# A change to a kernel

A Trainium2 kernel in raw Bass. Each change is traced through the code before it is run; then its result is given, and at the end why.

## The inputs

From the reference program:

~~~python
kernel_name = 'mk_conv_attn_hybrid_d2_conv_nhwc768_r4_7c8586'
~~~

The reference program's inputs, by name, type and shape:

~~~text
x: float32 [16, 16, 16, 192]
L0_conv_W1: float32 [192, 192]
L0_conv_b1: float32 [192]
L1_attn_ln_w: float32 [192]
L1_attn_ln_b: float32 [192]
L1_attn_W_hidden: float32 [768, 192]
L1_attn_b_hidden: float32 [768]
L1_attn_W_qk: float32 [32, 192]
L1_attn_b_qk: float32 [32]
L1_attn_gamma: float32 [2, 32]
L1_attn_beta: float32 [2, 32]
L1_attn_W_out: float32 [192, 384]
L1_attn_b_out: float32 [192]
L1_ffn_Wr: float32 [8, 192]
L1_ffn_Wi: float32 [8, 768, 192]
L1_ffn_bi: float32 [8, 768]
L1_ffn_Wo: float32 [8, 192, 768]
L1_ffn_bo: float32 [8, 192]
~~~

## The kernel

This version passes the check below. Parts that the changes do not touch are left out, as marked.

~~~python
from contextlib import ExitStack
import numpy as np
import concourse.bass as bass
from concourse import mybir
IMAGES, SIDE, D = 16, 16, 192
TOKENS = IMAGES * SIDE * SIDE
SEQ = SIDE * SIDE
P = 128
HALVES = SEQ // P
GROUPS = 32
GC = D // GROUPS
BLOCK = 3
# ... lines 13 to 17 left out
HID = 2 * D
QK = 32
EXPERTS, FF = 8, 768
FCHUNKS = FF // P
KA = P
KB = D - P
BIAS_HI, BIAS_LO = KB, 96
KBB = BIAS_LO + 1
VR = HID + EXPERTS
SLICE = VR + HID
OUT_W = D + EXPERTS
assert 2 * KB == P and BIAS_LO > BIAS_HI
REGION = TOKENS + P
SPARE = EXPERTS * REGION
# ... lines 32 to 46 left out
SCALED = IMAGES - 4
# ... lines 48 to 54 left out
CONST_AT, CONST_W = {}, 0
# ... lines 56 to 61 left out
        lo, _ = CONST_AT[name]
# ... lines 63 to 101 left out
def wait(eng, sem, value):
    if isinstance(value, int) and value <= 0:
        return
    eng.wait_ge(sem, value)
def wait_alone(eng, sem, value, held):
    eng.wait_ge(held, 16)
    eng.wait_ge(sem, value)
class Chain:
    def __init__(self, eng, sem):
        self.eng, self.sem, self.count, self.extra = eng, sem, 0, 0
# ... lines 112 to 114 left out
    def wait(self):
        self.eng.wait_ge(self.sem, self.count + self.extra)
# ... lines 117 to 119 left out
def pipeline(eng, step, first, last, ahead, behind, unroll=1, parity=False, chain=None, per=0, upto=None, skip=0):
# ... lines 121 to 124 left out
    lo, hi = behind + 1 + skip, (n if upto is None else upto) - ahead
# ... lines 126 to 140 left out
def build(nc, x, consts, w1, b1, ln_w, ln_b, w_hid, w_qk, b_hid, b_qk, b_i, gamma, beta, w_out, w_out_t, b_out, b_col, w_r,
# ... lines 142 to 144 left out
    ds = bass.ds
    lists = nc.dram_tensor("lists", (SPARE + TWO, ROW), f32, kind="Internal").ap()
    ctx = ExitStack()
    with ctx:
        def sb(name, shape, dt=f32):
            return ctx.enter_context(nc.sbuf_tensor(name, shape, dt))
        def sem(name):
            return ctx.enter_context(nc.semaphore(name))
        const = sb("const", [P, CONST_W])
        def K(name, rows=P):
            lo, hi = CONST_AT[name]
            return const[0:rows, lo:hi]
        w_o_sb = sb("w_o_sb", [P, EXPERTS, FCHUNKS, D])
        X = sb("X", [P, IMAGES * HALVES, D])
# ... lines 159 to 173 left out
        mixed = conv_only[0:FCH, NKC * D:(NKC + NFC) * D].rearrange("p (k c) -> p k c", c=D)
        stats = sb("stats", [P, HALVES, 6])
        mom = sb("mom", [P, HALVES, 2])
        w_qk_sb = sb("w_qk_sb", [P, 2, QK])
        w_qk_hi = sb("w_qk_hi", [P, 2, QK], f32r)
# ... lines 179 to 189 stand in the diff
        ln_neg = sb("ln_neg", [P, IMAGES * HALVES])
        ln_work = sb("ln_work", [P, IMAGES * HALVES])
        n_scale = sb("n_scale", [P, IMAGES * HALVES])
        n_bias = sb("n_bias", [P, IMAGES * HALVES])
        r_scale = sb("r_scale", [P, IMAGES * HALVES])
        r_bias = sb("r_bias", [P, IMAGES * HALVES])
# ... lines 196 to 199 left out
        nB_bias = sb("nB_bias", [KBB, SEQ], f32r)
        zT, qT, kT = (xc[0:QK, :, :, :].rearrange("p a t c -> p (a t c)")[:, n * SEQ:(n + 1) * SEQ] for n in range(3))
        hT = sb("hT", [P, 2, FCHUNKS, TWO])
        in_hT = hT[:, :, :, :].rearrange("p b f n -> p (b f n)")
        v_sb = in_hT[:, 0:HALVES * HID].rearrange("p (t c) -> p t c", c=HID)
# ... lines 205 to 211 left out
        u_scale = sb("u_scale", [P, HALVES])
        u_bias = sb("u_bias", [P, HALVES])
# ... lines 214 to 220 stand in the diff
        row_b = sb("row_b", [P, HALVES, ROW])
        before_bf = sb("before_bf", [P, P], bf16)
# ... lines 223 to 262 left out
        def late_buffer(width, rows=P):
            at = late_at[0]
            late_at[0] += width
            assert late_at[0] <= LATE * 2 * FF
            return late[0:rows, at:at + width]
        hid_in = late_buffer(2 * SLICE).rearrange("p (k f) -> p k f", k=2)
        b_hi = late_buffer(SLICE, KBB)
# ... lines 270 to 275 stand in the diff
        b_o_sb = sb("b_o_sb", [P, EXPERTS, D])
# ... lines 277 to 285 left out
        ps = ctx.enter_context(nc.psum_tensor("ps", [P, 8, 512], f32))
# ... lines 287 to 291 left out
        ps_z = ps[0:QK, 1, 0:SEQ]
        ps_sim = ps[:, 1, :].rearrange("p (t n) -> p t n", t=HALVES)
        ps_v = ps[:, 2:4, 0:HID]
        ps_vr = ps[:, 2:4, 0:VR]
        ps_av = ps[:, 2:4, :].rearrange("p b (k n) -> p (b k) n", n=SEQ)[:, 0:HID // P, :]
        ps_gate = ps[:, 4:6, :].rearrange("p b (k n) -> p (b k) n", n=SEQ)[:, 0:HID // P, :]
        ps_out = ps[:, 6, 0:HALVES * OUT_W].rearrange("p (t c) -> p t c", c=OUT_W)
# ... lines 299 to 303 left out
        ps_sums = ps[:, 7, prep_at[2]:prep_at[3]].rearrange("p (n e) -> p n e", n=2)
# ... lines 305 to 308 left out
        ld_const, ld_rest, ld_w1, ld_attn, ld_exp = (sem(f"ld_{n}") for n in ("const", "rest", "w1", "attn", "exp"))
        ld_x = [sem(f"ld_x{n}") for n in range(len(X_GROUPS))]
        ld_hid, ld_prep, wide_done, prep_ps, prep_done = (
            sem(n) for n in ("ld_hid", "ld_prep", "wide_done", "prep_ps", "prep_done"))
# ... lines 313 to 317 left out
        ones_set = sem("ones_set")
# ... lines 319 to 324 left out
        mix_ps, mix_done, conv_ps, conv_read = (
            sem(n) for n in ("mix_ps", "mix_done", "conv_ps", "conv_read"))
        scales_done = sem("scales_done")
        normed_done, nT_ps, nT_done, z_ps, z_done, qk_done = (
# ... lines 329 to 337 stand in the diff
            sem(n) for n in ("in_row_done", "prefix_ps", "prefix_read", "diff_done", "tanh_done",
                             "slots_done"))
        ids_a_done, ids_b_done, scattered = sem("ids_a_done"), sem("ids_b_done"), sem("scattered")
        sum_done = sem("sum_done")
# ... lines 342 to 362 left out
        def absent(i, n=IMAGES):
            return isinstance(i, int) and not 0 <= i < n
        def under_conv(i):
            return isinstance(i, int) and i == 0
        def tiles(i):
            return ds(i * HALVES, HALVES)
# ... lines 369 to 372 left out
        def pad_lists(eng, experts, done):
            eng.wait_ge(ends_done, 1)
            for e in experts:
                at = eng.value_load(list_end[0:1, e:e + 1], min_val=e * REGION, max_val=e * REGION + TOKENS)
                eng.dma_start(lists[ds(at, P), :], pad_rows[:, :]).then_inc(done, 16)
        @block.sync
        def _(sp):
            split = CONST_AT["ones"][1]
            sp.dma_start(const[:, 0:split], consts[:, 0:split]).then_inc(ld_const, 16)
            first = 0
            for n, (group, images) in enumerate(zip(ld_x, X_GROUPS)):
                here = slice(first * HALVES, (first + images) * HALVES)
                sp.dma_start(X[:, here, :], x[:, here, :]).then_inc(group, 16)
# ... lines 386 to 388 left out
                if n == 2:
# ... lines 390 to 392 left out
                    sp.dma_start(w_qk_sb[:, :, :], w_qk).then_inc(ld_hid, 16)
# ... lines 394 to 406 stand in the diff
            for e in range(EXPERTS):
# ... lines 408 to 413 left out
            def store(i):
                wait_alone(sp, t2_done, i + 1, ld_const)
                sp.dma_start(ov[:, tiles(i), :], X[:, tiles(i), :]).then_inc(stored, 16)
# ... lines 417 to 421 left out
            def load_tile(j, odd):
                at = sp.value_load(tile_row[0:1, ds(j, 1)], min_val=0, max_val=SPARE)
                n = rows_of(j)
                sp.dma_start(slot_rows[:, odd, 0:n, 0:ROW],
                             lists[ds(at, n * P), :].rearrange("(p t) c -> p t c", t=n)).then_inc(rows_in[odd], 16)
            sp.wait_ge(tiles_done, 2)
            sp.wait_ge(scattered, 16 * 2 * HALVES * (IMAGES - 2))
# ... lines 429 to 431 left out
            def load_next(j, odd):
                wait_alone(sp, sT_ps, j - 1, ld_const)
# ... lines 434 to 440 left out
            sp.wait_ge(scattered, 16 * 2 * HALVES * IMAGES)
# ... lines 442 to 448 left out
        def _(pool):
            chain = Chain(pool, pool_self)
# ... lines 451 to 457 stand in the diff
            chain.link(pool.memset(ln_b_wide, 0.0))
# ... lines 459 to 465 stand in the diff
                    last = pool.tensor_scalar(b_wide[:, k, :], K("ones", KC), b_col_sb[:, k:k + 1], None, ALU.mult)
# ... lines 467 to 477 left out
                chain.link(pool.tensor_copy(before_bf[:, :], K("before")))
                pool.tensor_copy(ones_bf[:, :], K("ones")).then_inc(bf_set, 1)
                pool.wait_ge(bf_set, 1)
            def conv_step(i, odd):
                if isinstance(i, int) and i == IMAGES - 2:
                    set_up_lists()
                if not absent(i + 3):
                    wait(pool, xn_done, i + 2)
                    wait(pool, sq_done, i + 2)
                    wait_alone(pool, gmean_done, i + 4, ld_const)
                    pool.tensor_tensor(grouped(xc[:, 1 - odd, :, :]), grouped(X[:, tiles(i + 3), :]),
                                       over_channels(gmean[:, :]), ALU.subtract).then_inc(xc_done, 1)
                if isinstance(i, int) and i == 0:
                    widen()
                if not absent(i + 2):
                    wait_alone(pool, grs_done, i + 3, ld_const)
                    wait(pool, coef_ps, i + 2)
# ... lines 495 to 497 left out
            def attn_step(i):
                r = i - 1
                if not absent(r):
# ... lines 501 to 511 stand in the diff
                        ids = rows[:, :, ID:ID + 1].bitcast(i32)
                        pool.tensor_tensor(ids, ids, next_ids[:, :].unsqueeze(2), ALU.add).then_inc(ids_done, 1)
                    wait_alone(pool, row_a_done, r + 1, ld_const)
                    pool.tensor_copy(row_b[:, :, DATA:ROW], row_a[:, :, DATA:ROW]).then_inc(row_b_done, 1)
                    wait_alone(pool, ids_a_done, r + 1, ld_const)
                    pool.wait_ge(ids_b_done, r + 1)
                    pool.wait_ge(row_b_done, r + 1)
                    pool.wait_ge(weights_done, r + 1)
                    pool.wait_ge(slots_done, r + 1)
                    for c, rows in enumerate((row_a, row_b)):
                        for t in range(HALVES):
# ... lines 523 to 529 stand in the diff
            def add_rows(j, odd, nth):
                n = rows_of(j)
                pool.wait_ge(y_done[odd], nth)
                wait(pool, added, added_before(j))
                pool.tensor_tensor(y_id[:, odd, 0:n], y_row[:, odd, 0:n], no_offset[:, 0:n],
                                   ALU.add).then_inc(id_done[odd], 1)
                wait_alone(pool, id_done[odd], nth, ld_const)
# ... lines 537 to 548 left out
        def _(act):
            act.dma_start(w1_sb[0:KC, :, :], w1).then_inc(ld_w1, 16)
            act.dma_start(w1_sb[KC:KC + 1, NKC - 1, :], b1).then_inc(ld_w1, 16)
            def normalise(i):
                wait(act, nT_ps, i)
                act.wait_ge(scales_done, 1 if isinstance(i, int) and i <= 2 else 2)
                for t in range(HALVES):
                    at = ds(i * HALVES + t, 1)
                    for dst, src in ((slice(0, D), slice(0, D)), (slice(D, WIDE), slice(KA, D))):
                        last = act.activation(normed[:, t, dst].unsqueeze(1), X[:, at, src], ACT.Identity,
                                              bias=n_bias[:, at], scale=n_scale[:, at])
                last.then_inc(normed_done, 1)
            def weight_high_parts():
# ... lines 562 to 567 left out
                act.activation(w_hi[:, :, HID:VR], hid_in[:, :, HID:VR], ACT.Copy).then_inc(hi_done, 1)
            def bias_high_parts():
                act.wait_ge(parts_done, 1)
                act.wait_ge(prep_ps, 1)
                hi, lo = slice(BIAS_HI, BIAS_HI + 1), slice(BIAS_LO, BIAS_LO + 1)
# ... lines 573 to 578 stand in the diff
                hi, lo = slice(BIAS_HI, BIAS_HI + 1), slice(BIAS_LO, BIAS_LO + 1)
                act.activation(w_lo[hi, 1, VR:SLICE], ps_b_hid[hi, :], ACT.Copy)
                act.activation(b_hi[lo, VR:SLICE].bitcast(f32r), ps_b_hid[lo, :], ACT.Copy).then_inc(bias_hi_done, 1)
            def conv_step(i, odd):
                if not absent(i + 3):
                    act.wait_ge(xc_done, i + 4)
                    wait(act, gsq_in, i + 3)
# ... lines 586 to 595 left out
                if not absent(i + 1):
                    act.wait_ge(coef_ps, i + 2)
                    act.activation(coef[0:KC, :, :], ps_coef, ACT.Copy).then_inc(coef_done, 1)
                if isinstance(i, int) and i == 0:
                    weight_high_parts()
            pipeline(act, conv_step, **CONV)
# ... lines 602 to 616 stand in the diff
                    act.wait_ge(sim_done, i + 1)
                    act.activation(attnT[:, :, :], simT[:, :, :], ACT.Square).then_inc(attn_done, 1)
                if not absent(i):
                    act.wait_ge(gate_ps, i + 1)
                    act.activation(gateT[:, :, :], ps_gate, ACT.Silu).then_inc(gate_done, 1)
                if not absent(i + 1):
# ... lines 623 to 628 stand in the diff
                    act.activation(tanh_d[:, :], diff[:, :], ACT.Tanh, scale=0.5).then_inc(tanh_done, 1)
                    wait_alone(act, u_done, r + 1, ld_const)
                    for t in range(HALVES):
                        at = ds(r * HALVES + t, 1)
# ... lines 633 to 643 stand in the diff
            def moe_step(j, odd):
                if not absent(j + 1, MOE_TILES):
                    if isinstance(j, int) and j + 1 == FIRST_TILES:
                        act.wait_ge(tiles_done, 6)
                    e = act.value_load(tile_expert[0:1, ds(j + 1, 1)], min_val=0, max_val=EXPERTS - 1)
                    wait(act, h_ps, j * (FCHUNKS // 2))
                    for k in range(2):
                        here = slice(k * FF, (k + 1) * FF)
                        act.activation(we_hi[:, 1 - odd, here].unsqueeze(1), we_all[:, ds(e, 1), here],
                                       ACT.Copy).then_inc(we_hi_done, 1)
# ... lines 654 to 663 left out
                if not absent(j + 1, MOE_TILES):
# ... lines 665 to 667 left out
                    act.activation(sB[:, 0:n], ps_sT[:, 1, 0:n], ACT.Copy).then_inc(sT_hi_done, 1)
# ... lines 669 to 672 left out
        def _(dve):
# ... lines 674 to 692 left out
            def weight_low_parts():
# ... lines 694 to 701 left out
                dve.tensor_tensor(w_lo[:, :, HID:VR], hid_in[:, :, HID:VR], w_hi[:, :, HID:VR].bitcast(f32),
                                  ALU.subtract).then_inc(parts_done, 1)
            def bias_low_parts():
                dve.wait_ge(bias_hi_done, 1)
                dve.wait_ge(parts_done, 1)
                hi, lo = slice(BIAS_HI, BIAS_HI + 1), slice(BIAS_LO, BIAS_LO + 1)
                dve.tensor_tensor(w_lo[lo, 1, 0:HID], ps_b_hid[lo, :], b_hi[lo, 0:HID], ALU.subtract)
# ... lines 709 to 714 stand in the diff
            def gate_bias_low():
                dve.wait_ge(bias_hi_done, 2)
                lo = slice(BIAS_LO, BIAS_LO + 1)
                dve.tensor_tensor(w_lo[lo, 1, VR:SLICE], ps_b_hid[lo, :], b_hi[lo, VR:SLICE],
                                  ALU.subtract).then_inc(prep_done, 1)
            def low_parts(i):
                wait_alone(dve, nT_hi_done, i + 1, ld_const)
                dve.tensor_tensor(nA_lo[:, :], ps_nT[:, 0, :], nA_hi.bitcast(f32), ALU.subtract)
                dve.tensor_tensor(nB[KB:P, :], ps_nT[KB:P, 1, :], nB[KB:P, :].bitcast(f32),
                                  ALU.subtract).then_inc(nT_done, 1)
            def conv_step(i, odd):
                if not absent(i + 3):
                    dve.wait_ge(gsum_done, i + 4)
                    wait(dve, xc_done, i + 3)
# ... lines 729 to 731 left out
                if not absent(i - 1):
                    dve.wait_ge(conv_ps, i)
                    dve.tensor_tensor(X[:, tiles(i - 1), :], X[:, tiles(i - 1), :], ps_conv,
                                      ALU.add).then_inc(conv_read, 1)
                if not absent(i + 2):
# ... lines 737 to 739 left out
                    wait(dve, xn_done, i + 2)
# ... lines 741 to 793 left out
            def first_scales(lo, hi):
                mean, var, rs = moments[:, lo:hi, 0], moments[:, lo:hi, 1], rs1[:, lo:hi]
                v, neg, work = ln_var[:, lo:hi], ln_neg[:, lo:hi], ln_work[:, lo:hi]
                dve.tensor_scalar(neg, var, -0.5, -0.5 * LN_EPS, ALU.mult, ALU.add)
                chain.link(dve.tensor_scalar(v, var, LN_EPS, None, ALU.add))
                chain.link(rsqrt(rs, v, neg, work))
                chain.mark(dve.tensor_scalar(r_scale[:, lo:hi], rs, 1.0, None, ALU.add))
                chain.link(dve.tensor_tensor(a_scale[:, lo:hi], v, rs, ALU.mult))
                chain.link(dve.tensor_tensor(a_scale[:, lo:hi], a_scale[:, lo:hi], r_scale[:, lo:hi], ALU.mult))
                dve.scalar_tensor_tensor(r_bias[:, lo:hi], mean, -1.0, rs, ALU.mult, ALU.mult)
            def second_scales(lo, hi):
                mean, var, rs = moments[:, lo:hi, 0], moments[:, lo:hi, 1], rs1[:, lo:hi]
                v, neg, work = ln_var[:, lo:hi], ln_neg[:, lo:hi], ln_work[:, lo:hi]
                ns, nb = n_scale[:, lo:hi], n_bias[:, lo:hi]
                chain.link(dve.tensor_tensor(work, var, rs, ALU.mult))
                chain.link(dve.tensor_tensor(work, work, rs, ALU.mult))
                dve.tensor_scalar(neg, work, -0.5, -0.5 * LN_EPS, ALU.mult, ALU.add)
                chain.link(dve.tensor_scalar(v, work, LN_EPS, None, ALU.add))
                chain.link(dve.tensor_tensor(a_scale[:, lo:hi], a_scale[:, lo:hi], v, ALU.mult))
                chain.link(rsqrt(ns, v, neg, work))
                chain.link(dve.tensor_tensor(a_scale[:, lo:hi], a_scale[:, lo:hi], ns, ALU.mult))
                chain.link(dve.tensor_tensor(ns, ns, rs, ALU.mult))
                dve.scalar_tensor_tensor(nb, mean, -1.0, ns, ALU.mult, ALU.mult).then_inc(scales_done, 1)
            def conv_or_scales(i, odd):
# ... lines 818 to 822 left out
                if isinstance(i, int) and i == SCALED:
                    first_scales(0, SCALED * HALVES)
                if isinstance(i, int) and i == SCALED + 1:
                    second_scales(0, SCALED * HALVES)
# ... lines 827 to 838 stand in the diff
                own = logits[:, :, :].unsqueeze(3).broadcast_to(shape)
                dve.tensor_tensor(above[:, :, :, :], other, own, ALU.is_gt)
                chain.link(dve.tensor_tensor(equal[:, :, :, :], other, own, ALU.is_equal))
                lower = K("lower").rearrange("p (a b) -> p a b", b=EXPERTS).unsqueeze(1).broadcast_to(shape)
                chain.link(dve.tensor_tensor(equal[:, :, :, :], equal[:, :, :, :], lower, ALU.mult))
                chain.link(dve.tensor_tensor(above[:, :, :, :], above[:, :, :, :], equal[:, :, :, :], ALU.add))
                chain.link(dve.tensor_reduce(rank[:, :, :], above[:, :, :, :], AX.X, ALU.add))
# ... lines 846 to 848 left out
                chain.link(last)
# ... lines 850 to 855 stand in the diff
                chain.link(dve.tensor_tensor(picked[:, :, :], chosen[:, :, :], both, ALU.mult))
                chain.link(dve.tensor_reduce(top[:, :, :], picked[:, :, :].rearrange(
                    "p c (t e) -> p c t e", e=EXPERTS), AX.X, ALU.add))
                chain.mark(dve.tensor_tensor(diff[:, :], top[:, 0, :], top[:, 1, :], ALU.subtract))
# ... lines 860 to 864 left out
            def place(r):
                wait_alone(dve, prefix_read, r + 1, ld_const)
                wait(dve, scattered, r * (16 * 2 * HALVES))
# ... lines 868 to 870 left out
                with nc.allow_low_precision(reason="whole numbers below 2**24"):
                    dve.tensor_reduce(slots[:, :, :], picked[:, :, :].rearrange("p c (t e) -> p c t e", e=EXPERTS),
                                      AX.X, ALU.add).then_inc(slots_done, 1)
# ... lines 874 to 877 left out
                last.then_inc(weights_done, 1)
            def make_table(ends, firsts, rows_short, before, per, out_n):
                steps, at = ("tile_rows", "tile_at") if per == P else ("pair_rows", "pair_at")
# ... lines 881 to 897 left out
                dve.tensor_reduce(table[:, out_n, :], table_parts[:, :, :], AX.X, ALU.add).then_inc(table_in, 1)
# ... lines 899 to 903 left out
            def store_table(n, lo, hi, from_lo):
# ... lines 905 to 907 left out
                dve.tensor_scalar(tile_expert[:, lo:hi], ps_table[n][:, P + from_lo:P + from_lo + hi - lo],
                                  float(EXPERTS - 1), None, ALU.min).then_inc(tiles_done, 1)
                dve.wait_ge(tiles_done, 2 * n + 2)
            def first_table():
                make_table(list_earlier[:, :], K("list_base"), TWO - 1, 0, TWO, 0)
# ... lines 913 to 919 stand in the diff
                wait(dve, u_pow_done, r)
# ... lines 921 to 936 stand in the diff
                    last = dve.scalar_tensor_tensor(logits[:, t, :], r_sum, mean_left[:, t:t + 1], both_parts[:, t, :],
                                                    ALU.mult, ALU.add)
                chain.link(last)
            def scale_tokens(r):
                wait_alone(dve, u_pow_done, r + 1, ld_const)
                work = newton[:, 0:HALVES]
                chain.link(dve.tensor_tensor(work, u_neg[:, :], u_pow[:, :], ALU.mult))
                chain.link(dve.tensor_tensor(work, work, u_pow[:, :], ALU.mult))
                wait(dve, row_a_done, r)
                chain.link(dve.scalar_tensor_tensor(u_scale[:, :], work, 1.5, u_pow[:, :], ALU.add, ALU.mult))
                dve.scalar_tensor_tensor(u_bias[:, :], mom[:, :, 0], -1.0, u_scale[:, :],
                                         ALU.mult, ALU.mult).then_inc(u_done, 1)
                wait(dve, tanh_done, r)
                dve.tensor_tensor(diff[:, :], diff[:, :], u_scale[:, :], ALU.mult).then_inc(diff_done, 1)
            def attn_step(i):
                r = i - 1
                if not absent(r):
                    finish_tokens(r)
# ... lines 955 to 969 stand in the diff
                    dve.wait_ge(gate_done, i + 1)
                    for k, (lo, hi) in enumerate(((0, 2), (2, 3))):
                        dve.wait_ge(av_ps, 2 * i + 1 + k)
                        dve.tensor_tensor(gatedT[:, lo:hi, :], ps_av[:, lo:hi, :], gateT[:, lo:hi, :],
                                          ALU.mult).then_inc(gated_done, 1)
# ... lines 975 to 987 stand in the diff
            dve.tensor_copy(list_end[:, :], list_at[:, :]).then_inc(ends_done, 1)
            def moe_step(j, odd):
                if not absent(j + 1, MOE_TILES):
# ... lines 991 to 995 left out
                    for k in range(2):
                        here = slice(k * FF, (k + 1) * FF)
                        wait_alone(dve, we_hi_done, 2 * j + 3 + k, ld_const)
# ... lines 999 to 1001 left out
                if not absent(j + 1, MOE_TILES):
                    n = rows_of(j + 1)
                    wait_alone(dve, sT_hi_done, j + 2, ld_const)
                    dve.tensor_tensor(sA_lo[:, 0:n * P], ps_sT[:, 0, 0:n * P], sA_hi[:, 0:n * P].bitcast(f32),
                                      ALU.subtract)
                    dve.tensor_tensor(sB[KB:P, 0:n * P], ps_sT[KB:P, 1, 0:n * P], sB[KB:P, 0:n * P].bitcast(f32),
                                      ALU.subtract).then_inc(sT_done, 1)
                    dve.tensor_copy(meta[:, ds(j + 1, 1), 0:n, :],
                                    slot_rows[:, 1 - odd, 0:n, ID:WEIGHT + 1].bitcast(i32).unsqueeze(1)).then_inc(meta_done, 1)
# ... lines 1011 to 1014 left out
                if not absent(j - 1, MOE_TILES):
# ... lines 1016 to 1019 left out
                    wait(dve, added, added_before(p - 1))
# ... lines 1021 to 1033 left out
                    store_table(2, PAIRS, MOE_TILES, 0)
            pipeline(dve, moe_step, **MOE, skip=2)
# ... lines 1036 to 1042 stand in the diff
                pe.transpose(dst[:, 0, here], rows[:, 0:KA], K("ident"))
                return pe.transpose(dst[:, 1, here], rows[:, KA:WIDE], K("ident"))
# ... lines 1045 to 1050 left out
            def transpose_normed(i):
                pe.wait_ge(normed_done, i + 1)
# ... lines 1053 to 1056 left out
            def folded_bias(dst, source, bias):
                mm(dst, ln_b_wide[:, 0, :], source[:, 0, :], True, False)
                mm(dst, ln_b_wide[0:KB, 1, :], source[0:KB, 1, :], False, False)
                return mm(dst, K("bias_rows", 1), bias, False, True)
            def prepare_gate():
                pe.wait_ge(prep_done, 1)
                folded_bias(ps_b_hid, hid_in[:, :, VR:SLICE], b_hid_sb[:, VR:SLICE]).then_inc(prep_ps, 1)
# ... lines 1064 to 1070 stand in the diff
                    mm(ps_sums[:, 0, :], K("ones", KC), w_r_sb[:, k, :], k == 0, k == NKC - 1)
                for k in range(NKC):
                    mm(ps_sums[:, 1, :], b_wide[:, k, :], w_r_sb[:, k, :], k == 0, k == NKC - 1)
                for c in range(HID // P):
# ... lines 1075 to 1078 left out
            def conv_step(i, odd):
# ... lines 1080 to 1099 left out
                if not absent(i + 4):
                    pe.wait_ge(gsum_in, i + 5)
                    wait(pe, gmean_done, i + 4)
                    mm(ps_gsum, K("ones"), gsum[:, :]).then_inc(gsum_done, 1)
# ... lines 1104 to 1109 left out
                if not absent(i):
                    pe.wait_ge(mix_done, i + 1)
                    wait(pe, conv_read, i)
                    mm(ps_conv[:, 0, :], K("inv0a", FCH), mixed[:, 0, :], True, False)
                    mm(ps_conv[:, 0, :], K("inv0b", FCH), mixed[:, 1, :], False, True)
                    mm(ps_conv[:, 1, :], K("inv1b", FCH), mixed[:, 1, :], True, False)
                    mm(ps_conv[:, 1, :], K("inv1c", FCH), mixed[:, 2, :], False, True).then_inc(conv_ps, 1)
                if not absent(i + 3):
                    pe.wait_ge(gsq_in, i + 4)
# ... lines 1119 to 1125 stand in the diff
                wA, wB, wA_lo, wB_lo = hi[:, 0, columns], hi[:, 1, columns], lo[:, 0, columns], lo[0:KBB, 1, columns]
                pairs = ((wA, nA_hi[:, at]), (wA, nA_lo[:, at]), (wB, nB[:, at]), (wB_lo, nB_bias[:, at]),
                         (wA_lo, nA_hi[:, at]))
                for n, (w, x_part) in enumerate(pairs):
# ... lines 1130 to 1132 left out
            def z_product(i):
                pe.wait_ge(nT_done, i + 1)
                pe.wait_ge(nB_bias_done, i + 1)
                products(ps_z, w_qk_hi, w_qk_lo, slice(0, QK), False).then_inc(z_ps, 1)
# ... lines 1137 to 1142 left out
            def attn_step(i):
# ... lines 1144 to 1148 left out
                if not absent(i):
                    pe.wait_ge(qk_done, i + 1)
                    for t in range(HALVES):
                        last = mm(ps_sim[:, t, :], kT[:, t * P:(t + 1) * P], qT[:, :])
                    last.then_inc(sim_ps, 1)
                if not absent(i):
                    gates(0)
                    gates(1)
                    gates(2).then_inc(gate_ps, 1)
                if not absent(i + 1) and not under_conv(i + 1):
# ... lines 1159 to 1165 stand in the diff
                    attend(2).then_inc(av_ps, 1)
                if not absent(r):
                    pe.wait_ge(in_row_done, r + 1)
                    wait(pe, prefix_read, r)
                    mm(ps_rows_before, before_bf[:, :], in_row[:, :])
                    mm(ps_rows_all, ones_bf[:, :], in_row[:, :]).then_inc(prefix_ps, 1)
                if not absent(i + 1):
# ... lines 1173 to 1183 stand in the diff
            pipeline(pe, attn_step, **ATTN)
            pe.wait_ge(tiles_done, 2)
            def moe_step(j, odd):
                if not absent(j, MOE_TILES):
# ... lines 1188 to 1191 left out
                    for f in range(FCHUNKS):
                        if f == 3 and not absent(j - 1, MOE_TILES):
                            e = pe.value_load(tile_expert[0:1, ds(j - 1, 1)], min_val=0, max_val=EXPERTS - 1)
                        if f % 2 == 0:
                            wait(pe, h_done, (j - 1) * (FCHUNKS // 2) + f // 2 + 1)
# ... lines 1197 to 1228 left out
def kernel(x, L0_conv_W1, L0_conv_b1, L1_attn_ln_w, L1_attn_ln_b, L1_attn_W_hidden, L1_attn_b_hidden,
# ... lines 1230 to 1253 left out
    arrays = {
        "x": np.ascontiguousarray(np.asarray(x).reshape(ROWS_P, P, D).swapaxes(0, 1)), "consts": shape_constants(),
        "w1": packed(L0_conv_W1, KC), "b1": np.asarray(L0_conv_b1).reshape(1, D),
        "ln_w": columns(L1_attn_ln_w), "ln_b": columns(L1_attn_ln_b),
        "w_hid": w_hid, "w_qk": w_qk, "b_hid": b_hid,
        "b_qk": np.asarray(L1_attn_b_qk).reshape(1, -1), "b_i": np.ascontiguousarray(b_i.T),
# ... lines 1260 to 1266 stand in the diff
    }
    nc = bacc.Bacc("TRN2", target_bir_lowering=False, num_devices=1)
# ... lines 1269 to 1276 left out
~~~

## The check

Each version is built for the chip and then run in the instruction-level simulator with its race detector on. The run must end, and the outputs must be finite and agree with the reference within bounds. A version can fail by a data race, a semaphore race, a deadlock, NaN or inf, wrong values, a read of memory that it has not written, or a refusal by the build. The simulator fills memory that was never written with NaN and refuses most reads of bytes that still belong to an earlier tile.

## Change 1, to the kernel above

~~~diff
--- before.py
+++ after.py
@@ -179,11 +179,12 @@
         w_qk_lo = sb("w_qk_lo", [P, 2, QK], f32r)
         w_out_sb = sb("w_out_sb", [P, HID // P, OUT_W])
         sums = sb("sums", [P, 2, EXPERTS])
-        r_sum, r_bias_out = sums[:, 0, :], sums[:, 1, :]
+        r_sum = sums[:, 0, :]
+        out_bias = sb("out_bias", [KBB, OUT_W], f32r)
+        bias_select = sb("bias_select", [KBB, P], f32r)
         a_scale = sb("a_scale", [P, IMAGES * HALVES])
         ln_sb = sb("ln_sb", [P, 2, 2])
         gb_sb = sb("gb_sb", [QK, 4])
-        b_out_sb = sb("b_out_sb", [P, D])
         w_r_sb = sb("w_r_sb", [KC, NKC, EXPERTS])
         rs1 = sb("rs1", [P, IMAGES * HALVES])
         ln_var = sb("ln_var", [P, IMAGES * HALVES])
@@ -214,7 +215,7 @@
         u_pow = sb("u_pow", [P, HALVES])
         minus_half = sb("minus_half", [P, HALVES])
         next_ids = sb("next_ids", [P, HALVES], i32)
-        from_base = sb("from_base", [P, HALVES, EXPERTS])
+        base_r = sb("base_r", [P, HALVES, EXPERTS])
         both_parts = sb("both_parts", [P, HALVES, EXPERTS])
         mean_left = sb("mean_left", [P, HALVES])
         row_a = sb("row_a", [P, HALVES, ROW])
@@ -270,6 +271,7 @@
         b_hid_sb, b_qk_sb, b_qk_hi = late_buffer(SLICE, 1), late_buffer(QK, 1), late_buffer(QK, KBB)
         w_out_t_sb = late_buffer(NKC * HID, KC).rearrange("p (k f) -> p k f", k=NKC)
         b_col_sb = late_buffer(NKC, KC)
+        out_b, out_b_hi = (sb(n, [KBB, OUT_W]) for n in ("out_b", "out_b_hi"))
         b_wide = late_buffer(NKC * P, KC).rearrange("p (k n) -> p k n", k=NKC)
         ln_b_wide = late_buffer(2 * KBB).rearrange("p (k n) -> p k n", k=2)
         b_i_sb = sb("b_i_sb", [P, EXPERTS * FCHUNKS])
@@ -329,9 +331,9 @@
             sem(n) for n in ("normed_done", "nT_ps", "nT_done", "z_ps", "z_done", "qk_done"))
         v_ps, v_done, sim_ps, sim_done, attn_done, gate_ps, gate_done = (
             sem(n) for n in ("v_ps", "v_done", "sim_ps", "sim_done", "attn_done", "gate_ps", "gate_done"))
-        av_ps, gated_done, out_ps, base_done, t2_done = (
-            sem(n) for n in ("av_ps", "gated_done", "out_ps", "base_done", "t2_done"))
-        weights_done, l1_done, out_read = sem("weights_done"), sem("l1_done"), sem("out_read")
+        av_ps, gated_done, out_ps, t2_done = (
+            sem(n) for n in ("av_ps", "gated_done", "out_ps", "t2_done"))
+        weights_done, out_read = sem("weights_done"), sem("out_read")
         u_var_done, u_pow_done, u_done = sem("u_var_done"), sem("u_pow_done"), sem("u_done")
         row_a_done, row_b_done = sem("row_a_done"), sem("row_b_done")
         in_row_done, prefix_ps, prefix_read, diff_done, tanh_done, slots_done = (
@@ -394,13 +396,14 @@
                     sp.dma_start(w_r_sb[:, :, :], w_r).then_inc(ld_prep, 16)
                     sp.dma_start(w_out_t_sb, w_out_t).then_inc(ld_prep, 16)
                     sp.dma_start(b_col_sb, b_col).then_inc(ld_prep, 16)
+                    for row in (BIAS_HI, BIAS_LO):
+                        sp.dma_start(out_b[row:row + 1, 0:D], b_out).then_inc(ld_prep, 16)
                     sp.dma_start(b_hid_sb, b_hid).then_inc(ld_prep, 16)
                     sp.dma_start(b_qk_sb, b_qk).then_inc(ld_prep, 16)
                     sp.dma_start(w_out_sb[:, :, 0:D], w_out).then_inc(ld_prep, 16)
             sp.dma_start(b_i_sb[:, :], b_i).then_inc(ld_attn, 16)
             sp.dma_start(gb_sb[:, 0:2], gamma).then_inc(ld_attn, 16)
             sp.dma_start(gb_sb[:, 2:4], beta).then_inc(ld_attn, 16)
-            sp.dma_start(b_out_sb[:, :], b_out.partition_broadcast(P)).then_inc(ld_attn, 16)
             sp.dma_start(b_o_sb[:, :, :], b_o.partition_broadcast(P)).then_inc(ld_attn, 16)
             for e in range(EXPERTS - LATE):
                 sp.dma_start(we_all[:, e, :], w_i[:, e, :]).then_inc(ld_wi, 16)
@@ -451,7 +454,11 @@
             last_rows = ((coef[KC:KC + 1, NKC - 1, :], 1.0),
                          (nB_bias[KB:KBB - 1, :].bitcast(f32), 0.0),
                          (nB_bias[BIAS_HI:BIAS_HI + 1, :].bitcast(f32), 1.0),
-                         (nB_bias[BIAS_LO:BIAS_LO + 1, :].bitcast(f32), 1.0))
+                         (nB_bias[BIAS_LO:BIAS_LO + 1, :].bitcast(f32), 1.0),
+                         (out_bias[0:KBB - 1, :].bitcast(f32), 0.0),
+                         (bias_select[0:KBB - 1, :].bitcast(f32), 0.0),
+                         (bias_select[BIAS_HI:BIAS_HI + 1, :].bitcast(f32), 1.0),
+                         (bias_select[BIAS_LO:BIAS_LO + 1, :].bitcast(f32), 1.0))
             for n, (dst, value) in enumerate(last_rows):
                 pool.memset(dst, value).then_inc(ones_set, 1)
                 pool.wait_ge(ones_set, n + 1)
@@ -459,7 +466,7 @@
             pool.wait_ge(ld_const, 16)
             def widen():
                 pool.wait_ge(ld_hid, 16 * 4)
-                pool.wait_ge(ld_prep, 16 * 6)
+                pool.wait_ge(ld_prep, 16 * 8)
                 for row in (BIAS_HI, BIAS_LO):
                     pool.tensor_copy(ln_b_wide[:, :, row:row + 1], ln_sb[:, 1, :].unsqueeze(2))
                 for k in range(NKC):
@@ -501,11 +508,6 @@
                     wait_alone(pool, u_var_done, r + 1, ld_const)
                     wait(pool, u_done, r)
                     pool.tensor_tensor(u_pow[:, :], u_var[:, :], minus_half[:, :], ALU.pow).then_inc(u_pow_done, 1)
-                if not absent(i):
-                    whole = X[:, tiles(i), :]
-                    wait_alone(pool, sum_done, i + 1, ld_const)
-                    pool.tensor_tensor(whole, whole, b_out_sb[:, :].unsqueeze(1).broadcast_to((P, HALVES, D)),
-                                       ALU.add).then_inc(base_done, 1)
                 if not absent(r):
                     wait(pool, scattered, r * (16 * 2 * HALVES))
                     for rows, ids_done in ((row_a, ids_a_done), (row_b, ids_b_done)):
@@ -523,7 +525,7 @@
                             pool.indirect_dma_start(
                                 out=lists, out_offset=bass.IndirectOffsetOnAxis(ap=slots[:, c, t:t + 1], axis=0),
                                 in_=rows[:, t, :], in_offset=None).then_inc(scattered, 16)
-            pool.wait_ge(ld_attn, 16 * 5)
+            pool.wait_ge(ld_attn, 16 * 4)
             pipeline(pool, attn_step, **ATTN)
             pad_lists(pool, range(EXPERTS // 2, EXPERTS), padded_late)
             pool.wait_ge(stored, 16 * (IMAGES + 1))
@@ -573,6 +575,11 @@
                 act.activation(w_lo[hi, 1, 0:HID], ps_b_hid[hi, :], ACT.Copy)
                 act.activation(b_hi[lo, 0:HID].bitcast(f32r), ps_b_hid[lo, :], ACT.Copy)
                 act.activation(w_qk_lo[hi, 1, :], ps_b_qk[hi, :], ACT.Copy)
+                act.wait_ge(ones_set, 8)
+                act.activation(out_bias[hi, 0:D], out_b[hi, 0:D], ACT.Copy)
+                act.activation(out_bias[hi, D:OUT_W], ps_sums[hi, 1, :], ACT.Copy)
+                act.activation(out_b_hi[lo, 0:D].bitcast(f32r), out_b[lo, 0:D], ACT.Copy)
+                act.activation(out_b_hi[lo, D:OUT_W].bitcast(f32r), ps_sums[lo, 1, :], ACT.Copy)
                 act.activation(b_qk_hi[lo, :].bitcast(f32r), ps_b_qk[lo, :], ACT.Copy).then_inc(bias_hi_done, 1)
             def gate_bias_high():
                 act.wait_ge(prep_ps, 2)
@@ -602,15 +609,10 @@
             def attn_step(i):
                 r = i - 1
                 if not absent(i):
-                    wait_alone(act, normed_done, i + 1, ld_const)
-                    for t in range(HALVES):
-                        at = ds(i * HALVES + t, 1)
-                        last = act.activation(X[:, at, :], X[:, at, :], ACT.Identity, bias=r_bias[:, at],
-                                              scale=r_scale[:, at])
-                    last.then_inc(sum_done, 1)
-                if not absent(i):
                     act.wait_ge(v_ps, i + 1)
-                    act.activation(v_sb[:, :, :], ps_v, ACT.Silu).then_inc(v_done, 1)
+                    act.activation(v_sb[:, :, :], ps_v, ACT.Silu)
+                    wait(act, out_read, i)
+                    act.activation(base_r[:, :, :], ps_vr[:, :, HID:VR], ACT.Copy).then_inc(v_done, 1)
                 if not absent(i):
                     act.wait_ge(sim_ps, i + 1)
                     act.activation(simT[:, :, :], ps_sim, ACT.Relu, scale=1.0 / SEQ).then_inc(sim_done, 1)
@@ -623,6 +625,23 @@
                     act.wait_ge(nT_ps, i + 2)
                     act.activation(nB_bias[0:KB, :], ps_nT[0:KB, 1, :], ACT.Copy).then_inc(nB_bias_done, 1)
                     act.activation(n_hi[:, :, :], ps_nT, ACT.Copy).then_inc(nT_hi_done, 1)
+                if not absent(i):
+                    wait_alone(act, normed_done, i + 1, ld_const)
+                    for t in range(HALVES):
+                        at = ds(i * HALVES + t, 1)
+                        last = act.activation(X[:, at, :], X[:, at, :], ACT.Identity, bias=r_bias[:, at],
+                                              scale=r_scale[:, at])
+                    last.then_inc(sum_done, 1)
+                if not absent(i + 2):
+                    normalise(i + 2)
+                if not absent(i + 1):
+                    act.wait_ge(z_ps, i + 2)
+                    act.activation(zT[:, :], ps_z, ACT.Silu).then_inc(z_done, 1)
+                    act.wait_ge(z_done, i + 2)
+                    for n, dst in enumerate((qT, kT)):
+                        last = act.activation(dst[:, :], zT[:, :], ACT.Identity, bias=gb_sb[:, 2 + n:3 + n],
+                                              scale=gb_sb[:, n:n + 1])
+                    last.then_inc(qk_done, 1)
                 if not absent(r):
                     wait(act, scattered, r * (16 * 2 * HALVES))
                     act.wait_ge(diff_done, r + 1)
@@ -633,11 +652,7 @@
                         last = act.activation(row_a[:, t, DATA:ROW].unsqueeze(1), X[:, at, :], ACT.Identity,
                                               bias=u_bias[:, t:t + 1], scale=u_scale[:, t:t + 1])
                     last.then_inc(row_a_done, 1)
-                if not absent(i + 1):
-                    act.wait_ge(z_ps, i + 2)
-                    act.activation(zT[:, :], ps_z, ACT.Silu).then_inc(z_done, 1)
-                if not absent(i + 2):
-                    normalise(i + 2)
+            act.wait_ge(ld_attn, 16 * 4)
             pipeline(act, attn_step, **ATTN)
             act.wait_ge(ld_wi, 16 * EXPERTS)
             act.wait_ge(tiles_done, 2)
@@ -709,6 +724,8 @@
                 dve.tensor_tensor(w_qk_lo[lo, 1, :], ps_b_qk[lo, :], b_qk_hi[lo, :], ALU.subtract)
                 for row in (hi, lo):
                     dve.memset(w_lo[row, 1, HID:VR].bitcast(f32), 0.0)
+                dve.tensor_tensor(out_bias[lo, 0:D], out_b[lo, 0:D], out_b_hi[lo, 0:D], ALU.subtract)
+                dve.tensor_tensor(out_bias[lo, D:OUT_W], ps_sums[lo, 1, :], out_b_hi[lo, D:OUT_W], ALU.subtract)
                 dve.tensor_copy(w_out_sb[:, :, D:OUT_W], ps_out_r)
                 dve.tensor_copy(sums[:, :, :], ps_sums).then_inc(prep_done, 1)
                 dve.wait_ge(prep_done, 1)
@@ -827,12 +844,6 @@
                 if isinstance(i, int) and i == SCALED + 2:
                     gate_bias_low()
             pipeline(dve, conv_or_scales, **CONV, chain=chain, per=12)
-            def query_key(i):
-                dve.wait_ge(z_done, i + 1)
-                for n, dst in enumerate((qT, kT)):
-                    last = dve.tensor_scalar(dst[:, :], zT[:, :], gb_sb[:, n:n + 1], gb_sb[:, 2 + n:3 + n],
-                                             ALU.mult, ALU.add)
-                last.then_inc(qk_done, 1)
             def choose(r):
                 shape = (P, HALVES, EXPERTS, EXPERTS)
                 other = logits[:, :, :].unsqueeze(2).broadcast_to(shape)
@@ -850,6 +861,7 @@
                 by_expert = chosen[:, :, :].rearrange("p c (t e) -> p e c t", e=EXPERTS)
                 with nc.allow_low_precision(reason="whole numbers up to 2"):
                     dve.tensor_reduce(in_row[:, :], by_expert, AX.XY, ALU.add).then_inc(in_row_done, 1)
+            def weigh(r):
                 dve.tensor_tensor(in_first[:, :], chosen[:, 0, 0:EXPERTS], chosen[:, 1, 0:EXPERTS], ALU.add)
                 both = logits[:, :, :].rearrange("p t e -> p (t e)").unsqueeze(1).broadcast_to(
                     (P, 2, HALVES * EXPERTS))
@@ -913,7 +925,7 @@
                 after_pairs(list_first[:, :], K("list_base"), FIRST_TILES)
             def finish_tokens(r):
                 dve.wait_ge(out_ps, r + 1)
-                dve.wait_ge(base_done, r + 1)
+                dve.wait_ge(sum_done, r + 1)
                 dve.tensor_tensor(X[:, tiles(r), :], X[:, tiles(r), :], ps_out[:, :, 0:D], ALU.add).then_inc(t2_done, 1)
                 wait_alone(dve, t2_done, r + 1, ld_const)
                 token_moments(r)
@@ -921,16 +933,11 @@
                 dve.tensor_scalar(u_neg[:, :], mom[:, :, 1], -0.5, -0.5 * LN_EPS, ALU.mult, ALU.add)
                 dve.tensor_scalar(u_var[:, :], mom[:, :, 1], LN_EPS, None, ALU.add).then_inc(u_var_done, 1)
                 dve.tensor_tensor(mean_left[:, :], moments[:, tiles(r), 0], mom[:, :, 0], ALU.subtract)
-                dve.tensor_tensor(both_parts[:, :, :], ps_out[:, :, D:OUT_W], from_base[:, :, :],
-                                  ALU.add).then_inc(out_read, 1)
-            def logits_of_base(i):
-                dve.wait_ge(v_done, i + 1)
-                wait(dve, out_read, i)
                 for t in range(HALVES):
-                    a = a_scale[:, ds(i * HALVES + t, 1)]
-                    last = dve.scalar_tensor_tensor(from_base[:, t, :], ps_vr[:, t, HID:VR], a, r_bias_out,
+                    a = a_scale[:, ds(r * HALVES + t, 1)]
+                    last = dve.scalar_tensor_tensor(both_parts[:, t, :], base_r[:, t, :], a, ps_out[:, t, D:OUT_W],
                                                     ALU.mult, ALU.add)
-                last.then_inc(l1_done, 1)
+                last.then_inc(out_read, 1)
             def logits_of_tokens(r):
                 wait_alone(dve, out_read, r + 1, ld_const)
                 for t in range(HALVES):
@@ -955,15 +962,9 @@
                 if isinstance(i, int) and i == IMAGES:
                     dve.wait_ge(table_ps, 1)
                     store_table(0, 0, FIRST_TILES, 0)
-                if not absent(i):
-                    logits_of_base(i)
                 if not absent(r):
                     logits_of_tokens(r)
                     choose(r)
-                    scale_tokens(r)
-                if isinstance(i, int) and i == 0:
-                    first_scales(SCALED * HALVES, IMAGES * HALVES)
-                    second_scales(SCALED * HALVES, IMAGES * HALVES)
                 if not absent(i + 1) and not under_conv(i + 1):
                     low_parts(i + 1)
                 if not absent(i):
@@ -975,13 +976,16 @@
                 if isinstance(i, int) and i == IMAGES - 1:
                     chain.link(dve.tensor_copy(list_earlier[:, :], list_at[:, :]))
                 if not absent(r):
+                    weigh(r)
+                    scale_tokens(r)
                     count(r)
                     place(r)
-                if not absent(i + 1):
-                    query_key(i + 1)
+                if isinstance(i, int) and i == 0:
+                    first_scales(SCALED * HALVES, IMAGES * HALVES)
+                    second_scales(SCALED * HALVES, IMAGES * HALVES)
                 if isinstance(i, int) and i == IMAGES - 1:
                     first_table()
-            dve.wait_ge(ld_attn, 16 * 5)
+            dve.wait_ge(ld_attn, 16 * 4)
             dve.wait_ge(pads_ready, 1)
             dve.wait_ge(ld_rest, 16)
             pipeline(dve, attn_step, **ATTN, chain=chain, per=15)
@@ -1036,7 +1040,7 @@
         @block.tensor
         def _(pe):
             pe.wait_ge(ld_const, 16)
-            pe.wait_ge(ones_set, 4)
+            pe.wait_ge(ones_set, 8)
             def mm(dst, lhsT, rhs, start=True, stop=True):
                 return pe.matmul(dst, lhsT, rhs, start=start, stop=stop)
             def turn_rows(dst, rows, here):
@@ -1064,7 +1068,7 @@
             def prepare():
                 pe.wait_ge(wide_done, 1)
                 pe.wait_ge(ld_hid, 16 * 4)
-                pe.wait_ge(ld_prep, 16 * 6)
+                pe.wait_ge(ld_prep, 16 * 8)
                 folded_bias(ps_b_hid, hid_in[:, :, 0:HID], b_hid_sb[:, 0:HID])
                 folded_bias(ps_b_qk, w_qk_sb, b_qk_sb)
                 for k in range(NKC):
@@ -1119,7 +1123,7 @@
                     wait(pe, grs_done, i + 3)
                     mm(ps_gsq, K("ones"), gsq[:, :]).then_inc(gsq_done, 1)
             pipeline(pe, conv_step, **CONV)
-            pe.wait_ge(ld_attn, 16 * 5)
+            pe.wait_ge(ld_attn, 16 * 4)
             pe.wait_ge(bf_set, 1)
             pe.wait_ge(prep_done, 2)
             def products(dst, hi, lo, columns, n_first, at=slice(0, SEQ)):
@@ -1159,7 +1163,6 @@
                     transpose_normed(i + 1)
                 if not absent(i):
                     pe.wait_ge(v_done, i + 1)
-                    pe.wait_ge(l1_done, i + 1)
                     pe.wait_ge(attn_done, i + 1)
                     attend(0)
                     attend(1).then_inc(av_ps, 1)
@@ -1173,11 +1176,14 @@
                     z_product(i + 1)
                 if not absent(i):
                     wait(pe, out_read, i)
-                    pe.wait_ge(gated_done, 2 * i + 2)
                     for t in range(HALVES):
-                        for c in range(HID // P):
+                        mm(ps_out[:, t, :], bias_select[:, :], out_bias[:, :], True, False)
+                    for c in range(HID // P):
+                        if c != 1:
+                            pe.wait_ge(gated_done, 2 * i + 1 + c // 2)
+                        for t in range(HALVES):
                             last = mm(ps_out[:, t, :], gatedT[:, c, t * P:(t + 1) * P], w_out_sb[:, c, :],
-                                      c == 0, c == HID // P - 1)
+                                      False, c == HID // P - 1)
                     last.then_inc(out_ps, 1)
                 if isinstance(i, int) and i == IMAGES - 1:
                     turn_table((0,))
@@ -1260,7 +1266,7 @@
         "gamma": np.ascontiguousarray(np.asarray(L1_attn_gamma).T),
         "beta": np.ascontiguousarray(np.asarray(L1_attn_beta).T),
         "w_out": packed(L1_attn_W_out, P), "w_out_t": packed(np.asarray(L1_attn_W_out).T, KC),
-        "b_out": np.asarray(L1_attn_b_out),
+        "b_out": np.asarray(L1_attn_b_out).reshape(1, D),
         "b_col": np.ascontiguousarray(np.asarray(L1_attn_b_out).reshape(NKC, KC).T),
         "w_r": packed(L1_ffn_Wr, KC),
         "w_i": w_i, "w_o": packed(L1_ffn_Wo, P), "b_o": np.asarray(L1_ffn_bo),
~~~

### Trace

1. The diff, in order.
 - Buffers: `r_bias_out` and `b_out_sb` go; `out_bias` [97, 200] and `bias_select` [97, 128] (both f32r) and `out_b`, `out_b_hi` [97, 200] arrive; `from_base` becomes `base_r`.
 - Semaphores: `base_done` and `l1_done` go.
 - SP: two one-row loads of `b_out` on `ld_prep`; the broadcast load leaves `ld_attn`.
 - Pool: four more memsets on `ones_set`; `ld_prep` 8, `ld_attn` 4; the bias add to X is removed.
 - ACT: fills row 64 of `out_bias` and row 96 of `out_b_hi`; copies router columns to `base_r`; the residual activation moves later; query/key arrives from DVE; `normalise` precedes z.
 - DVE: fills row 96 of `out_bias`; `logits_of_base` and `query_key` go; `choose` is split by `weigh`; scales move to the step's end; `both_parts` is computed from `base_r` and `ps_out`.
 - PE: `ones_set` 8; no `l1_done` wait; `ps_out` (bank 6) gets a bias matmul per half, then c outside t with start False.
 - Host: `b_out` becomes [1, D].

2. Counts. KB = 192 - 128 = 64, so BIAS_HI = 64, BIAS_LO = 96, KBB = 97. `last_rows` has 4 + 4 = 8 entries, matching `ones_set` 8. `ld_prep` was 6 and two row loads make 8. `ld_attn` keeps b_i, gamma, beta and b_o, so 64 = 16 * 4. All agree.

3. Are all bytes of `out_bias` and `bias_select` written before PE reads them? Memsets zero rows 0 to 95 of both, then put 1.0 in rows 64 and 96 of `bias_select`. Row 64 of `out_bias` comes from ACT after `act.wait_ge(ones_set, 8)`. Row 96 comes from DVE in two pieces, 0:D and D:OUT_W, before the `prep_done` increment. PE waits `prep_done` 2. The ACT row reaches PE through `bias_hi_done`, on which DVE waits first. The two DMA-filled rows of `out_b` are covered because PE waits `ld_prep` 128 before `prep_ps`, and ACT waits `prep_ps`. Nothing reads the unwritten rows of `out_b`.

4. Operand rules. DVE's `out_b[lo]` and `out_b_hi[lo]` both start at partition 96, one quadrant. `ps_sums[lo, 1, :]` is the only PSUM input of its instruction. In `scalar_tensor_tensor(both_parts, base_r, a, ps_out)` only `ps_out` is in PSUM, and the SBUF inputs start at partition 0. The bias matmul takes f32r on both sides, K = 97, M = 128, N = 200. Growth is about 800 * 3 + 512 - 768 = 2144 bytes per partition; the total cannot be formed from the printed lines.

5. `base_r` lifetime. ACT writes it for image i after `wait(act, out_read, i)`. DVE reads image r in `finish_tokens(r)` and increments `out_read` to r + 1. For i = 0 the wait vanishes; for i = 7 it needs 7, raised after image 6 was read. The read is after the write: `out_ps` r + 1 follows PE's attend, which waits `v_done` r + 1, now raised by the `base_r` copy itself. That increment also covers both ACT reads of banks 2 and 3 before PE overwrites them as `ps_av`, so the dropped `l1_done` wait had no remaining reader to protect.

6. Could `out_read` before `v_done` deadlock? At step i, ACT needs `out_read` i from DVE's `finish_tokens(i - 1)`. DVE needs `out_ps` i, which PE raised in step i - 1, and `sum_done` i, which ACT raised in step i - 1. That ACT residual waited only `normed_done` i, from an earlier normalise. DVE also passes `u_var_done` without waiting on ACT. No cycle.

7. Query/key on ACT. In step i it waits `z_ps` i + 2, which PE raises after `nT_done` (DVE `low_parts(i + 1)`) and after the prefix products (`in_row_done`, raised in `choose` before `low_parts`). ACT reaches `diff_done` only afterwards, while DVE raises that in `scale_tokens`, after `gate_done` and `av_ps`, both already possible. Overwriting qT and kT is safe: z(i + 1) follows sim(i) on PE, matmuls complete in order, and ACT waits `z_ps`. `gb_sb` is covered by ACT's new `ld_attn` wait.

8. Moved scales. `normalise(3)` in ACT step 1 needs `scales_done` 2, raised at the end of DVE step 0; DVE step 0 needs nothing from ACT step 1. Images 12 to 15 use those columns much later. It closes.

9. X updates. The old chain ACT, Pool, DVE becomes ACT then DVE through `dve.wait_ge(sum_done, r + 1)`. No other writer remains between them. The removed Pool wait on `sum_done` guarded only its own add.

10. `gated_done`. c = 0 waits 2i + 1 (chunks 0 and 1), c = 1 waits nothing, c = 2 waits 2i + 2. DVE increments after chunks 0:2 and then 2:3, so it matches.

11. The accumulation in `ps_out`. It is `ps[:, 6, 0:HALVES * OUT_W]`: columns 0 to 199 for t = 0 and 200 to 399 for t = 1, 1600 bytes, all in one 2 KiB bank, all 128 partitions. Do two open groups survive here? The first loop issues `mm(ps_out[:, t, :], bias_select[:, :], out_bias[:, :], True, False)` for both halves.
 - t = 0, start True: bits of bank 6 cleared, columns 0 to 199 hold the bias, their bits set.
 - t = 1, start True: bits of the entire bank are cleared, columns 200 to 399 hold the bias and are set. Bits of 0 to 199 are now clear, data intact.
 - c = 0, t = 0, start False: bits clear, so the product overwrites the bias.
 - c = 0, t = 1: bits set, so it adds.
 - c = 1 and 2: both halves add.
 The Trainium skill's PSUM page says exactly this: a second `first_mm` in one bank and quadrant clears the first group's bits, and the first group's next matmul overwrites, with no error. The older order finished t = 0 before opening t = 1 and avoided it.

12. Effect. On every image the first 128 tokens receive the projection without `b_out` in columns 0:D and without `b_out @ w_r` in D:OUT_W; the second 128 are right. No other line adds the bias now: `b_out_sb` and `r_bias_out` are gone. X, moments, logits and expert choice all take the error. Values stay finite. The size depends on the drawn `b_out`, whose generator is not printed; a zero bias would hide the loss, yet the kernel spends hi/lo parts on it.

13. Weighing. The waits, lifetimes and initialisation traced above close on their lines. The unseen total space is a small risk. The fault in step 11 is certain on every schedule, since PE issues those matmuls in order. The forecast is finite but wrong outputs for half the tokens, unless the drawn bias happens to be zero.

Verdict before the run: it gives wrong values (chance of passing: 12 in 100).

### Result

The version failed with a data race.

~~~text
PsumBankConflict: PSUM bank conflict (core 0): PE WRITE(ps) and the earlier DVE READ(ps) both use PSUM bank 4, partitions 0-31, and nothing orders them: the earlier instruction is DVE instruction #383 and engine PE is only synchronized with DVE instructions through #382.
Prior Instruction I-3211 : DVE TensorTensor wait:S[conv_ps]>=16 out=[dt.float32@X_set+5760:[[6144, 128], [1, 384]]] in=[dt.float32@X_set+5760:[[6144, 128], [1, 384]], dt.float32@ps_set+2048:[[4096, 128], [1, 384]]] op=AluOpType.add  update:S[conv_read]++1
Current Instruction I-5235 :  PE Matmult out=[dt.float32@ps_set+2048:[[4096, 128], [1, 256]]] in=[dt.float32r@n_hi_set:[[512, 128], [1, 256]], dt.float32r@w_hi_set+392:[[1552, 128], [1, 128]]] start_tensor_calc=True stop_tensor_calc=False tile_size=(128, 128) tile_position=(0, 0) 
~~~

## Trying a fix

The trace did not find this race. PE's gate matmul (`w_hi` operand, 256 columns) writes bank 4 while DVE #383, the add waiting `conv_ps` 16, may still read `ps_conv` there. PE is ordered only through DVE #382. Inside the convolution, `wait(pe, conv_read, i)` reaches at most 15, so nothing there waits for image 15's read. Before the change, DVE's `query_key(0)` followed that read and raised the `qk_done` that PE awaits ahead of `gates(0)`; moving query/key to ACT lost the edge. PE must see `conv_read` at `IMAGES` before the gates. The old `qk_done` position implied exactly that, so waiting there closes no new cycle. Step 11's accumulation fault is separate and also needs mending: with both halves' groups open together in bank 6, only the first bias matmul may start, and the second then overwrites through clear bits.

~~~diff
--- before.py
+++ after.py
@@ -1152,4 +1152,5 @@
                     last.then_inc(v_ps, 1)
                 if not absent(i):
+                    pe.wait_ge(conv_read, IMAGES)
                     pe.wait_ge(qk_done, i + 1)
                     for t in range(HALVES):
@@ -1178,5 +1179,5 @@
                     wait(pe, out_read, i)
                     for t in range(HALVES):
-                        mm(ps_out[:, t, :], bias_select[:, :], out_bias[:, :], True, False)
+                        mm(ps_out[:, t, :], bias_select[:, :], out_bias[:, :], t == 0, False)
                     for c in range(HID // P):
                         if c != 1:
~~~

The last convolution read raises `conv_read` to 16, so PE cannot enter the gates before DVE #383 ends. The wait holds at once on later steps. With one start per image in bank 6, both bias halves stay and every product adds. The remaining risk is another order that DVE's `qk_done` or `l1_done` supplied to a left-out line, or a simulator rule against opening the second half without start. The printed waits otherwise close, so a pass is more likely than not. Chance of passing: 77 in 100.

The patched version stopped with an error in the simulator.

~~~text
RuntimeError: I-5280: start=False matmul into ps outside an open accumulation group in that PSUM bank (none started, already stopped, or the data belongs to another group): missing start=True?
~~~

### A second try, on top of the first

The bank 4 race is no longer reported: the `conv_read` wait did its work, and the run now stops at a refusal of the first try's accumulation patch. The message rejects a matmul with start False into `ps` outside an open group of its bank. I-5280 is likely in `ps_out`, bank 6. The bias matmul of t = 1 now has start False too, but t = 0's group is still open in that bank. Later, at c = 2, t = 0 passes stop True, and t = 1 follows with start False in that same bank. The message's "already stopped" fits the latter. Restoring separate starts alone would bring back the lost bias of step 11. A repair must finish one half before the other opens: bias with start, three products, stop, then the next half. Putting t outside c supplies that and cures that place.

~~~diff
--- before.py
+++ after.py
@@ -1179,9 +1179,8 @@
                     wait(pe, out_read, i)
                     for t in range(HALVES):
-                        mm(ps_out[:, t, :], bias_select[:, :], out_bias[:, :], t == 0, False)
-                    for c in range(HID // P):
-                        if c != 1:
-                            pe.wait_ge(gated_done, 2 * i + 1 + c // 2)
-                        for t in range(HALVES):
+                        mm(ps_out[:, t, :], bias_select[:, :], out_bias[:, :], True, False)
+                        for c in range(HID // P):
+                            if t == 0 and c != 1:
+                                pe.wait_ge(gated_done, 2 * i + 1 + c // 2)
                             last = mm(ps_out[:, t, :], gatedT[:, c, t * P:(t + 1) * P], w_out_sb[:, c, :],
                                       False, c == HID // P - 1)
~~~

Each half's group now opens with its bias, takes c = 0, 1 and 2 and stops before the next start, so that start clears only bits of a finished half and no False matmul lies outside a group. The `gated_done` waits at t = 0 cover t = 1, since PE runs in order. Left is a second order lost with `qk_done` or `l1_done`, or a wrong value that the stop hid. The unchanged sources make a pass likely. Chance of passing: 84 in 100.

The patched version passed the check.

The run confirms that the race and the refusal are gone and the outputs agree; the patched version was not run on a chip. The patch cures both faults, though no run tested either hunk alone. It gives up the change's order in `ps_out`: the second half's first products now follow the first half's wait for chunk 2. "A repair must finish one half before the other opens" is too strong: on hardware the PSUM page also allows one start for both, with disjoint columns; it was the simulator that refused the first try's form of it.

## Why change 1 failed

The rule that decides the race comes from the message, and the Trainium skill's PSUM page has it too: accesses by two engines to one bank and quadrant must be ordered. Before the change, DVE's `query_key(0)` followed the convolution pipeline in program order and protected these lines. Image 0's low parts are made under the convolution (`not under_conv(i + 1)` skips them later; the lines that make them are left out), so the new path through `z_ps` need not follow the last read, and the message reports that it does not. A chip could be harmed: an overlap raises `PSUM_COLLISION`, and an early gate write would replace sums not yet read. No run shows how often they would overlap on a chip.

The refusal rests on a stricter rule, the simulator's: this matmul without start needs a group still open in its bank. The same page has stop change nothing on hardware and lets a second group with clear bits overwrite.

The trace in hindsight. Step 7 went wrong by omission. That `z_ps` comes "after `nT_done` (DVE `low_parts(i + 1)`)" is true, but image 0's low parts run under the conv, and no prefix products precede its z, so neither orders the last conv read. The step checked the moved `qk_done` only for deadlock and for overwriting qT and kT. `ps_gate = ps[:, 4:6, :]`, the `ps_conv` read and the removed `query_key` pointed to the fault, though the line that places `ps_conv` is not printed and only the message gives its bank. No step visited the handover of bank 4 from conv to gates. Step 13's forecast of finite but wrong outputs was therefore false: the waits it counts as closed were never checked for this order.

Step 11's second fault is sound by the PSUM page. No run shows its wrong values, since the race stopped the version first and the first try already changed the start flag. The patched version does not have it: each half stops before the other half's start clears the bank's bits.

To carry over. When a semaphore's increment moves to another engine, list every earlier access on the old engine that the wait also covered, especially at the first trip after a pipeline whose PSUM banks are reused.
